# A change to a kernel

A Trainium2 kernel in raw Bass. Each change is traced through the code before it is run; then its result is given, and at the end why.

## The inputs

The reference program's inputs, by name, type and shape:

~~~text
x: float32 [3327, 256]
adj: float32 [3327, 3327]
L0_gnn_W1: float32 [64, 256]
L0_gnn_W2: float32 [64, 64]
L0_gnn_W3: float32 [64, 256]
L0_gnn_U1: float32 [2, 256, 256]
L0_gnn_U2: float32 [2, 256, 256]
L0_gnn_ln_g: float32 [256]
L0_gnn_ln_b: float32 [256]
L0_ffn_gamma: float32 [256]
L0_ffn_beta: float32 [256]
L0_ffn_Wr: float32 [256, 8]
L0_ffn_br: float32 [8]
L0_ffn_W1: float32 [8, 256, 512]
L0_ffn_b1: float32 [8, 512]
L0_ffn_W2: float32 [8, 512, 256]
L0_ffn_b2: float32 [8, 256]
~~~

## The kernel

This version passes the check below. Parts that the changes do not touch are left out, as marked.

~~~python
import concourse.bass as bass
from concourse import mybir
from contextlib import ExitStack
F32 = mybir.dt.float32
I32 = mybir.dt.int32
ALU = mybir.AluOpType
AX = mybir.AxisListType
ACT = mybir.ActivationFunctionType
P = 128
N = 3327
T = -(-N // P)
NP = T * P
LAST = N - (T - 1) * P
D = 256
DK = D // P
DA = 64
TOP_P = 0.9
EPS = 1e-5
CH = 512
# ... lines 20 to 26 stand in the diff
GROUPS = [(g, min(4, T - g)) for g in range(0, T, 4)]
# ... lines 28 to 43 stand in the diff
        gnn = ctx.enter_context(ExitStack())
        def sb(name, shape, dt=F32):
            return gnn.enter_context(nc.sbuf_tensor(name, shape, dt))
        def sb2(name, shape, dt=F32):
            return ctx.enter_context(nc.sbuf_tensor(name, shape, dt))
        def pb(name, cols=512):
            return ctx.enter_context(nc.psum_tensor(name, [P, cols], F32))
        def sem(name):
            return ctx.enter_context(nc.semaphore(name))
        h_dram = nc.dram_tensor("h_dram", (P, T, D), F32, kind="Internal").ap()
        X0 = sb("X0", [P, T, D + 1])
        Xf1 = sb("Xf1", [P, T, D + 1])
        Xa1 = sb("Xa1", [P, T, D])
        QK = sb("QK", [P, NP])
        QKn = sb("QKn", [P, NP])
        ident = sb("ident", [P, P])
        WqkT = sb("WqkT", [P, DK, P])
        W1 = sb("W1", [DA, D])
        W2T = sb("W2T", [DA, DA])
        U1T = sb("U1T", [P, 2, DK, D])
        U2T = sb("U2T", [P, 2, DK, D])
        qw = sb("qw", [DA, 2, P])
        xw = sb("xw", [P, 2, 2, D])
        xT = sb("xT", [P, 4, P])
        hb = sb("hb", [P, 2, D])
        stat = sb("stat", [P, T, 6])
        mv = sb("mv", [P, T, 2])
        rstd = sb("rstd", [P, T])
        banks = [pb(f"bank{i}") for i in range(8)]
        psL = banks[0:2]
        psT = banks[2:4]
        psR = banks[4:6]
        psA = banks[6]
        psM = banks[7]
        x_in, w_in, st_ok, sq_ok, id0, id1 = (sem(n) for n in ("x_in", "w_in", "st_ok", "sq_ok", "id0", "id1"))
        wq_ps, wq_ok, xn_ok, xt_ps, xt_ok, qk_ps, qk_ok, c1 = (sem(n) for n in (
            "wq_ps", "wq_ok", "xn_ok", "xt_ps", "xt_ok", "qk_ps", "qk_ok", "c1"))
        xall = Xf1[:, :, 0:D]
        with nc.Block() as block:
            @block.sync
            def _(sp):
# ... lines 85 to 87 left out
                sp.dma_start(WqkT[:, :, 0:DA], a["W3T"].rearrange("(k p) n -> p k n", p=P)).then_inc(w_in, 16)
                sp.dma_start(U1T[:, :, :, :], a["U1T"].rearrange("s (k p) n -> p s k n", p=P)).then_inc(w_in, 16)
                sp.dma_start(U2T[:, :, :, :], a["U2T"].rearrange("s (k p) n -> p s k n", p=P)).then_inc(w_in, 16)
                sp.wait_ge(w_in, 80)
            @block.gpsimd
            def _(pool):
                pool.memset(ident[:, :], 0.0).then_inc(id0, 1)
                pool.wait_ge(id0, 1)
                pool.affine_select(out=ident[:, :], in_=ident[:, :], compare_op=ALU.not_equal, fill=1.0,
                                   base=0, pattern=[[-1, P]], channel_multiplier=1).then_inc(id1, 1)
            @block.vector
            def _(dve):
# ... lines 100 to 109 left out
                dve.tensor_scalar(rstd[:, :], mv[:, :, 1], EPS, None, ALU.add).then_inc(st_ok, 1)
                dve.wait_ge(sq_ok, 1)
                dve.reciprocal(rstd[:, :], rstd[:, :]).then_inc(c1, 1)
                dve.wait_ge(wq_ps, 1)
                dve.tensor_copy(WqkT[:, :, DA:P], psM[:, 0:P].rearrange("p (k n) -> p k n", k=DK)).then_inc(wq_ok, 1)
                dve.wait_ge(c1, 3)
                for t in range(T):
                    dve.tensor_scalar(X0[:, t, 0:D], xall[:, t, :], mv[:, t, 0:1], rstd[:, t:t + 1],
                                      ALU.subtract, ALU.mult).then_inc(xn_ok, 1)
# ... lines 119 to 121 left out
            def _(act):
                act.wait_ge(st_ok, 1)
                act.activation(rstd[:, :], rstd[:, :], ACT.Sqrt).then_inc(sq_ok, 1)
                for t in range(T):
                    act.wait_ge(xt_ps, t + 1)
                    if t >= 1:
                        act.wait_ge(qk_ps, t)
                    act.copy(xT[:, 0:DK, :], psT[t % 2][:, 0:D].rearrange("p (k n) -> p k n", k=DK)).then_inc(xt_ok, 1)
                    act.wait_ge(qk_ps, t + 1)
                    act.copy(QK[:, t * P:(t + 1) * P], psL[t % 2][:, 0:P]).then_inc(qk_ok, 1)
            @block.tensor
            def _(pe):
                pe.wait_ge(w_in, 80)
                for k in range(DK):
                    last = pe.matmul(psM[:, k * DA:(k + 1) * DA], W1[:, k * P:(k + 1) * P], W2T[:, :],
                                     start=True, stop=True)
                last.then_inc(wq_ps, 1)
                pe.wait_ge(id1, 1)
                pe.wait_ge(wq_ok, 1)
                for t in range(T):
                    pe.wait_ge(xn_ok, t + 1)
                    if t >= 2:
                        pe.wait_ge(xt_ok, t - 1)
                    for k in range(DK):
                        last = pe.transpose(psT[t % 2][:, k * P:(k + 1) * P], X0[:, t, k * P:(k + 1) * P], ident[:, :])
                    last.then_inc(xt_ps, 1)
                    pe.wait_ge(xt_ok, t + 1)
                    if t >= 2:
                        pe.wait_ge(qk_ok, t - 1)
                    for k in range(DK):
                        last = pe.matmul(psL[t % 2][:, 0:P], WqkT[:, k, :], xT[:, k, :], start=(k == 0), stop=(k == DK - 1))
                    last.then_inc(qk_ps, 1)
        L = sb("L", [P, NP])
        E = sb("E", [P, 2, NP])
        M = sb("M", [P, NP])
        adj = sb("adj", [P, 2, HALF, P])
        AT = sb("AT", [P, 2, 4, P])
        CL = sb("CL", [P, 2, NC8])
        CE = sb("CE", [P, 2, NC8])
        U = sb("U", [P, WIN])
        cum = sb("cum", [P, WIN])
        wv = sb("wv", [P, WIN])
        ones = sb("ones", [P, WIN])
        nm = sb("nm", [P, 2])
        S = sb("S", [P, 2])
        st = sb("st", [P, 4])
        new = sb("new", [P, 4])
# ... lines 169 to 175 stand in the diff
        flT = sb("flT", [P, 32])
        fr = sb("fr", [P, 1])
        fg = sb("fg", [1, 4])
        open_i = sb("open_i", [1, 1], I32)
        sinv = sb("sinv", [P, 2])
        rinv = sb("rinv", [P, 1])
        hx = sb("hx", [P, 2, D])
        def step(s):
            Xf, Xa = (X0, X0) if s == 0 else (Xf1, Xa1)
            qk = QK if s == 0 else QKn
# ... lines 186 to 195 stand in the diff
                @block.sync
                def _(sp):
                    for h in range(2):
                        sp.dma_start(adj[:, h, :, :], a["adjT"][0, :, h * HALF:(h + 1) * HALF, :]).then_inc(adj_in[h], 16)
                    with sp.Fori(1, T) as i:
                        for h in range(2):
                            free = sp.snap(i * 2 - 1 + h)
                            src = a["adjT"][bass.ds(i, 1), :, h * HALF:(h + 1) * HALF, :]
                            sp.wait_ge(adj_used, free)
                            sp.dma_start(adj[:, h, :, :], src.rearrange("a p j n -> p (a j) n")).then_inc(adj_in[h], 16)
                @block.gpsimd
                def _(pool):
                    def put(i, p):
                        dst = h_dram[:, bass.ds(i, 1), :]
                        pool.wait_ge(h_ok, i + 1)
                        pool.dma_start(dst, hb[:, p:p + 1, :]).then_inc(h_out, 16)
                    if s == 0:
                        with pool.Fori(0, T // 2) as m:
                            put(m * 2, 0)
                            put(m * 2 + 1, 1)
                    else:
                        for p in range(2):
                            pool.dma_start(hx[:, p:p + 1, :], h_dram[:, p:p + 1, :]).then_inc(hx_in[p], 16)
                        with pool.Fori(0, T // 2 - 1) as m:
                            for p in range(2):
                                put(m * 2 + p, p)
                                pool.dma_start(hx[:, p:p + 1, :], h_dram[:, bass.ds(m * 2 + 2 + p, 1), :]).then_inc(hx_in[p], 16)
                        put(T - 2, 0)
                        put(T - 1, 1)
# ... lines 225 to 241 stand in the diff
                                jt = h * HALF + j
# ... lines 243 to 320 stand in the diff
                    def link(ins):
                        n[0] += 1
                        ins.then_inc(ch, 1)
                        dve.wait_ge(ch, n[0])
# ... lines 325 to 356 stand in the diff
                        link(dve.transpose(flT[:, :], fl[:, :]))
                        link(dve.tensor_reduce(fr[:, :], flT[:, :], AX.X, ALU.max))
                        for q in range(4):
                            last = dve.tensor_copy(fg[0:1, q:q + 1], fr[32 * q:32 * q + 1, :])
                        link(last)
# ... lines 362 to 427 stand in the diff
                            dve.tensor_tensor(E[:, p, :], E[:, p, :], M[:, :], ALU.subtract).then_inc(a_ok, 1)
                        with dve.Else():
# ... lines 430 to 441 stand in the diff
                        if s == 0:
# ... lines 443 to 467 stand in the diff
        xr = sb2("xr", [P, T, D])
        xn = sb2("xn", [P, T, D])
        xnT = sb2("xnT", [P, DK, NP])
        W1e = sb2("W1e", [P, DK, E8, HID])
        W2e = sb2("W2e", [P, HC, E8, D])
        b1T = sb2("b1T", [P, E8, HC])
        b2s = sb2("b2s", [E8, D])
        vec = sb2("vec", [P, 4, D])
        wr = sb2("wr", [P, DK, E8])
        brs = sb2("brs", [P, E8])
        idn = sb2("idn", [P, P])
        stat2 = sb2("stat2", [P, T, 6])
        mv2 = sb2("mv2", [P, T, 2])
        r1 = sb2("r1", [P, T])
        r2 = sb2("r2", [P, T])
        rl = sb2("rl", [P, T, E8])
        top = sb2("top", [P, T, E8])
        wf = sb2("wf", [P, T, E8])
        den = sb2("den", [P, T])
        wT = sb2("wT", [E8, T, P])
        (f_h, f_x, f_w, f_v, f_c, f_sq, f_sqd, f_xn, f_tp, f_te, f_rp, f_rl, f_ex, f_wf, f_wtp, f_wte, f_bp, f_be, i0, i1) = (
            sem(f"f_{k}") for k in range(20))
        with nc.Block() as block:
            @block.sync
            def _(sp):
                sp.dma_start(xn[:, :, :], h_dram).then_inc(f_h, 16)
                sp.dma_start(xr[:, :, :], a["x"].rearrange("(t p) d -> p t d", p=P)).then_inc(f_x, 16)
                sp.dma_start(vec[:, :, :], a["vec"]).then_inc(f_v, 16)
                sp.dma_start(wr[:, :, :], a["Wr"].rearrange("(k p) e -> p k e", p=P)).then_inc(f_v, 16)
                sp.dma_start(brs[:, :], a["br"]).then_inc(f_v, 16)
                sp.dma_start(b2s[:, :], a["b2"]).then_inc(f_v, 16)
                sp.dma_start(b1T[:, :, :], a["b1T"]).then_inc(f_v, 16)
                sp.dma_start(W1e[:, :, :, :], a["W1e"]).then_inc(f_w, 16)
                sp.dma_start(W2e[:, :, :, :], a["W2e"]).then_inc(f_w, 16)
                sp.wait_ge(f_w, 32)
            @block.gpsimd
            def _(pool):
                pool.memset(idn[:, :], 0.0).then_inc(i0, 1)
                pool.wait_ge(i0, 1)
# ... lines 507 to 509 left out
            def _(dve):
                n = [0]
                q = [0]
                def link(ins):
                    n[0] += 1
                    ins.then_inc(f_c, 1)
                    dve.wait_ge(f_c, n[0])
# ... lines 517 to 525 left out
                def rsqrt(r, var):
                    q[0] += 1
                    dve.tensor_scalar(r[:, :], var, EPS, None, ALU.add).then_inc(f_sq, 1)
                    dve.wait_ge(f_sqd, q[0])
                    link(dve.reciprocal(r[:, :], r[:, :]))
                def centre(dst, src, r):
                    for t in range(T):
                        last = dve.tensor_scalar(dst[:, t, :], src[:, t, :], mv2[:, t, 0:1], r[:, t:t + 1],
                                                 ALU.subtract, ALU.mult)
# ... lines 535 to 540 left out
                link(dve.tensor_tensor(xn[:, :, :], xn[:, :, :], over_tiles(0), ALU.mult))
                link(dve.tensor_tensor(xn[:, :, :], xn[:, :, :], over_tiles(1), ALU.add))
                dve.wait_ge(f_x, 16)
                link(dve.tensor_tensor(xr[:, :, :], xr[:, :, :], xn[:, :, :], ALU.add))
                moments(xr)
                rsqrt(r1, mv2[:, :, 1])
                link(dve.tensor_tensor(r2[:, :], r1[:, :], r1[:, :], ALU.mult))
                link(dve.tensor_tensor(r2[:, :], r2[:, :], mv2[:, :, 1], ALU.mult))
                rsqrt(r2, r2[:, :])
                link(dve.tensor_tensor(r1[:, :], r1[:, :], r2[:, :], ALU.mult))
                centre(xn, xr, r1)
                link(dve.tensor_tensor(xn[:, :, :], xn[:, :, :], over_tiles(2), ALU.mult))
                dve.tensor_tensor(xn[:, :, :], xn[:, :, :], over_tiles(3), ALU.add).then_inc(f_xn, 1)
                dve.wait_ge(f_rp, 1)
                link(dve.tensor_tensor(rl[:, :, :], banks[4][:, 0:T * E8].rearrange("p (t e) -> p t e", e=E8),
                                       brs[:, :].rearrange("p (a e) -> p a e", a=1).to_broadcast([P, T, E8]), ALU.add))
# ... lines 557 to 559 left out
                link(dve.tensor_tensor(wf[:, :, :], rl[:, :, :], top[:, :, 0:1].to_broadcast([P, T, E8]), ALU.subtract))
                dve.tensor_tensor(rl[:, :, :], rl[:, :, :], top[:, :, 1:2].to_broadcast([P, T, E8]), ALU.is_ge).then_inc(f_rl, 1)
                dve.wait_ge(f_rl, 1)
                dve.wait_ge(f_ex, 1)
                link(dve.tensor_tensor(wf[:, :, :], wf[:, :, :], rl[:, :, :], ALU.mult))
                link(dve.tensor_reduce(den[:, :], wf[:, :, :], AX.X, ALU.add))
                link(dve.reciprocal(den[:, :], den[:, :]))
                dve.tensor_tensor(wf[:, :, :], wf[:, :, :], den[:, :].rearrange("p (t a) -> p t a", a=1).to_broadcast([P, T, E8]),
                                  ALU.mult).then_inc(f_wf, 1)
                for t in range(T):
                    dve.wait_ge(f_bp, t + 1)
                    dve.tensor_tensor(xr[:, t, :], banks[6 + t % 2][:, 0:D], xr[:, t, :], ALU.add).then_inc(f_be, 1)
                dve.wait_ge(f_be, T)
            @block.scalar
            def _(act):
                for k, r in enumerate((r1, r1, r2)):
                    act.wait_ge(f_sq, k + 1)
                    act.activation(r[:, :], r[:, :], ACT.Sqrt).then_inc(f_sqd, 1)
                for g in range(T // 2):
                    act.wait_ge(f_tp, g + 1)
                    act.copy(xnT[:, :, g * 2 * P:(g + 1) * 2 * P],
                             banks[g % 4][:, :].rearrange("p (k n) -> p k n", k=DK)).then_inc(f_te, 1)
                act.wait_ge(f_rl, 1)
                act.activation(wf[:, :, :], wf[:, :, :], ACT.Exp).then_inc(f_ex, 1)
                for t in range(T):
                    act.wait_ge(f_wtp, t + 1)
                    act.copy(wT[:, t, :], banks[5][0:E8, (t % 4) * P:(t % 4 + 1) * P]).then_inc(f_wte, 1)
            @block.tensor
            def _(pe):
                pe.wait_ge(i1, 1)
                pe.wait_ge(f_xn, 1)
                for g in range(T // 2):
                    if g >= 4:
                        pe.wait_ge(f_te, g - 3)
                    for k in range(DK):
# ... lines 595 to 598 left out
                for t in range(T):
                    pe.wait_ge(f_te, t // 2 + 1)
                    for k in range(DK):
                        last = pe.matmul(banks[4][:, t * E8:(t + 1) * E8], xnT[:, k, t * P:(t + 1) * P], wr[:, k, :],
                                         start=(k == 0), stop=(k == DK - 1))
# ... lines 604 to 619 left out
        with nc.Block() as block:
            @block.tensor
            def _(pe):
                def up(m, e):
                    k8 = m * E8 + e
                    if not (isinstance(m, int) and e < 2):
                        pe.wait_ge(g_ok, k8 - 1)
                    for c in range(HC):
                        for k in range(DK):
                            last = pe.matmul(banks[2 * (e % 2) + c // 2][:, (c % 2) * 2 * P:(c % 2 + 1) * 2 * P],
                                             W1e[:, k, e, c * P:(c + 1) * P], xnT[:, k, bass.ds(m * 2 * P, 2 * P)],
                                             start=(k == 0), stop=(k == DK - 1))
                    last.then_inc(h_psd, 1)
                def down(m, e):
                    k8 = m * E8 + e
                    pe.wait_ge(g_ok, k8 + 1)
                    if not (isinstance(m, int) and e < 2):
# ... lines 637 to 649 left out
                with pe.Fori(1, NB) as m:
                    pair(m)
            @block.scalar
            def _(act):
                def pair(m):
                    for e in range(E8):
                        k8 = m * E8 + e
                        act.wait_ge(h_psd, k8 + 1)
                        if not (isinstance(m, int) and e < 2):
                            act.wait_ge(y_psd, k8 - 1)
                        for c in range(HC):
                            last = act.activation(G[:, e % 2, c, :], banks[2 * (e % 2) + c // 2][:, (c % 2) * 2 * P:(c % 2 + 1) * 2 * P],
                                                  ACT.Gelu, bias=b1T[:, e, c:c + 1])
                        last.then_inc(g_ok, 1)
                pair(0)
                with act.Fori(1, NB) as m:
                    pair(m)
            @block.vector
            def _(dve):
                ws = wfs
                def pair(m):
                    dve.tensor_copy(ws[:, :, :], wf[:, bass.ds(m * 2, 2), :])
                    dve.tensor_copy(acc[:, :, :], xr[:, bass.ds(m * 2, 2), :]).then_inc(xc, 1)
                    dve.wait_ge(xc, m + 1)
                    for e in range(E8):
                        k8 = m * E8 + e
                        dve.wait_ge(y_psd, k8 + 1)
                        for u in range(2):
                            dst = acc[:, u, :]
                            last = dve.scalar_tensor_tensor(dst, banks[4 + e % 2][:, u * D:(u + 1) * D], ws[:, u, e:e + 1],
                                                            acc[:, u, :], ALU.mult, ALU.add)
# ... lines 681 to 686 left out
                    if not (isinstance(m, int)):
# ... lines 688 to 691 left out
                with dve.Fori(1, NB) as m:
                    pair(m)
            @block.sync
            def _(sp):
                with sp.Fori(0, NB - 1) as m:
                    r0 = sp.snap(m * 2 * P)
                    sp.wait_ge(ob_ok, m + 1)
                    sp.dma_start(out[bass.ds(r0, 2 * P), :].rearrange("(u p) d -> p u d", u=2), ob[:, 0, :, :]).then_inc(o_done0, 16)
                sp.wait_ge(ob_ok, NB)
                sp.dma_start(out[(NB - 1) * 2 * P:(NB - 1) * 2 * P + P, :], ob[:, 0, 0, :]).then_inc(o_done0, 16)
                sp.dma_start(out[(NB - 1) * 2 * P + P:N, :], ob[0:LAST, 0, 1, :]).then_inc(o_done0, 16)
                sp.wait_ge(o_done0, 16 * (NB + 1))
_OUT = ((N, D), "float32")
def kernel(**inputs):
# ... lines 706 to 710 left out
    x = np.zeros((NP, D), np.float32)
    x[:N] = g["x"]
    adjp = np.zeros((NP, NP), np.float32)
    adjp[:N, :N] = g["adj"]
    lay = {
# ... lines 716 to 720 left out
        "U1T": g["L0_gnn_U1"].transpose(0, 2, 1),
        "U2T": g["L0_gnn_U2"].transpose(0, 2, 1),
# ... lines 723 to 725 left out
        "W1e": g["L0_ffn_W1"].reshape(E8, DK, P, HID).transpose(2, 1, 0, 3),
# ... lines 727 to 740 left out
~~~

## The check

Each version is built for the chip and then run in the instruction-level simulator with its race detector on. The run must end, and the outputs must be finite and agree with the reference within bounds. A version can fail by a data race, a semaphore race, a deadlock, NaN or inf, wrong values, a read of memory that it has not written, or a refusal by the build. The simulator fills memory that was never written with NaN and refuses most reads of bytes that still belong to an earlier tile. The race detector takes semaphore waits and drains, with what follows from them, as order. Queue order serves between TensorE's matmuls and transposes, except in the row-tile case below; on another engine it does not order a compute instruction's write after an earlier compute instruction's read, whatever the distance. It also counts as data races, when nothing orders them, two engines on one PSUM bank and 32-partition quadrant, reads included; two matmuls from different row tiles of one tiling mode into one bank and quadrant; and two Pool instructions in which different Q7 cores both read or both write the same 16 partitions, the cores being counted from each operand's start partition. A wait on an engine's compute instruction covers its earlier compute instructions. Most reads of SBUF or PSUM bytes last written under another tensor's name are refused, padding included.

## Change 1, to the kernel above

~~~diff
--- before.py
+++ after.py
@@ -20,7 +20,9 @@
 CHUNKS = [(c, min(CH, NP - c)) for c in range(0, NP, CH)]
 G8 = 8
 NC8 = T * G8
-WIN = 32
+WIN0 = 32
+WIN = 64
+AIM = 0.4 * WIN
 LN16 = 2.772588722239781
 MAGIC = 12582912.0
 HALF = T // 2
@@ -28,16 +30,19 @@
 E8 = 8
 HID = 512
 HC = HID // P
-def loop_pairs(eng, front, back):
-    front(0, 0)
-    front(1, 1)
-    back(0, 0)
-    with eng.Fori(0, T // 2 - 1) as m:
-        front(m * 2 + 2, 0)
-        back(m * 2 + 1, 1)
-        front(m * 2 + 3, 1)
-        back(m * 2 + 2, 0)
-    back(T - 1, 1)
+def run_turns(eng, turn):
+    for k in range(-2, 2):
+        turn(k, k % 2)
+    with eng.Fori(0, T // 2 - 2) as m:
+        turn(m * 2 + 2, 0)
+        turn(m * 2 + 3, 1)
+    for k in range(T - 2, T + 2):
+        turn(k, k % 2)
+def there(i):
+    return not isinstance(i, int) or 0 <= i < T
+def reach(eng, semaphore, value):
+    if not isinstance(value, int) or value > 0:
+        eng.wait_ge(semaphore, value)
 def build(nc, a, out):
     ctx = ExitStack()
     with ctx:
@@ -169,7 +174,7 @@
         und = sb("und", [P, 4], I32)
         hiF = sb("hiF", [P, 2])
         tF = sb("tF", [P, 2])
-        lo = sb("lo", [P, 1])
+        loF = sb("loF", [P, 2])
         sm = sb("sm", [P, 16])
         gei = sb("gei", [P, 2], I32)
         fl = sb("fl", [P, 32])
@@ -186,10 +191,10 @@
             adj_in = [sem(f"adj_in{h}_{s}") for h in range(2)]
             hx_in = [sem(f"hx_in{h}_{s}") for h in range(2)]
             (adj_used, qw_ok, lg_ps, lg_ev, cl_ok, e_ok, a_ok, t_ps,
-             t_ev, at_used, xw_ok, xt_ps, xt_ok, z_ps, h_ok, h_out, qn_ok, ch) = (
+             t_ev, at_used, xw_ok, xt_ps, xt_ok, z_ps, h_ok, h_out, ce_ok, ch) = (
                 sem(f"{name}_{s}") for name in (
                     "adj_used", "qw_ok", "lg_ps", "lg_ev", "cl_ok", "e_ok", "a_ok", "t_ps",
-                    "t_ev", "at_used", "xw_ok", "xt_ps", "xt_ok", "z_ps", "h_ok", "h_out", "qn_ok", "ch"))
+                    "t_ev", "at_used", "xw_ok", "xt_ps", "xt_ok", "z_ps", "h_ok", "h_out", "ce_ok", "ch"))
             NCH = len(CHUNKS)
             NG = len(GROUPS)
             with nc.Block() as block:
@@ -225,17 +230,47 @@
                     pool.wait_ge(h_out, 16 * T)
                 @block.tensor
                 def _(pe):
-                    def front(i, p):
-                        pe.wait_ge(qw_ok, i + 1)
-                        for c, (c0, w) in enumerate(CHUNKS):
-                            if not isinstance(i, int):
-                                pe.wait_ge(lg_ev, i * NCH + c - 1)
-                            elif i * NCH + c - 1 > 0:
-                                pe.wait_ge(lg_ev, i * NCH + c - 1)
-                            pe.matmul(psL[(i_par(p) * NCH + c) % 2][:, 0:w], qw[:, p, :], qk[0:DA, c0:c0 + w],
-                                      start=True, stop=True).then_inc(lg_ps, 1)
-                        if not isinstance(i, int) or i >= 2:
-                            pe.wait_ge(xw_ok, i - 1)
+                    def turned(i, p, g):
+                        g0, n = GROUPS[g]
+                        reach(pe, t_ev, i * NG + g - 1)
+                        for y in range(n):
+                            last = pe.transpose(psT[(p * NG + g) % 2][:, y * P:(y + 1) * P],
+                                                E[:, p, (g0 + y) * P:(g0 + y + 1) * P], ident[:, :])
+                        last.then_inc(t_ps, 1)
+                    def attend(i, p, between):
+                        pe.wait_ge(a_ok, i + 1)
+                        turned(i, p, 0)
+                        for g, (g0, n) in enumerate(GROUPS):
+                            if g + 1 < NG:
+                                turned(i, p, g + 1)
+                            if g == 1:
+                                between()
+                            pe.wait_ge(t_ev, i * NG + g + 1)
+                            if g == 0:
+                                reach(pe, xw_ok, i)
+                            for y in range(n):
+                                jt = g0 + y
+                                last = pe.matmul(psA[:, 0:D], AT[:, (p * NG + g) % 2, y, :], Xa[:, jt, 0:D],
+                                                 start=(jt == 0), stop=(jt == T - 1))
+                            last.then_inc(at_used, 1)
+                    def post_turn(i, p):
+                        pe.wait_ge(xw_ok, i + 1)
+                        reach(pe, h_ok, i)
+                        for y in range(4):
+                            last = pe.transpose(psM[:, y * P:(y + 1) * P], xw[:, p, y // 2, (y % 2) * P:(y % 2 + 1) * P],
+                                                ident[:, :])
+                        last.then_inc(xt_ps, 1)
+                    def post_products(i):
+                        pe.wait_ge(xt_ok, i + 1)
+                        for y in range(4):
+                            w = U1T if y < 2 else U2T
+                            last = pe.matmul(psM[:, 0:D], xT[:, y, :], w[:, s, y % 2, :], start=(y == 0), stop=(y == 3))
+                        if s == 0:
+                            for k in range(DK):
+                                last = pe.matmul(psM[:, D:D + P], WqkT[:, k, :], xT[:, 2 + k, :], start=(k == 0), stop=(k == 1))
+                        last.then_inc(z_ps, 1)
+                    def diffuse(i, p):
+                        reach(pe, xw_ok, i - 1)
                         for h in range(2):
                             pe.wait_ge(adj_in[h], i * 16 + 16)
                             for j in range(HALF):
@@ -243,78 +278,63 @@
                                 last = pe.matmul(psR[p][:, 0:D + 1], adj[:, h, j, :], Xf[:, jt, :],
                                                  start=(jt == 0), stop=(jt == T - 1))
                             last.then_inc(adj_used, 1)
-                    def turn(i, p, g):
-                        g0, n = GROUPS[g]
-                        if not isinstance(i, int) or i * NG + g - 1 > 0:
-                            pe.wait_ge(t_ev, i * NG + g - 1)
-                        for y in range(n):
-                            last = pe.transpose(psT[(i_par(p) * NG + g) % 2][:, y * P:(y + 1) * P],
-                                                E[:, p, (g0 + y) * P:(g0 + y + 1) * P], ident[:, :])
-                        last.then_inc(t_ps, 1)
-                    def back(i, p):
-                        pe.wait_ge(a_ok, i + 1)
-                        turn(i, p, 0)
-                        for g, (g0, n) in enumerate(GROUPS):
-                            if g + 1 < NG:
-                                turn(i, p, g + 1)
-                            if g + 2 == NG:
-                                last_turn = True
-                            pe.wait_ge(t_ev, i * NG + g + 1)
-                            if g == 0 and (not isinstance(i, int) or i >= 1):
-                                pe.wait_ge(h_ok, i)
-                            for y in range(n):
-                                jt = g0 + y
-                                last = pe.matmul(psA[:, 0:D], AT[:, (i_par(p) * NG + g) % 2, y, :], Xa[:, jt, 0:D],
-                                                 start=(jt == 0), stop=(jt == T - 1))
-                            last.then_inc(at_used, 1)
-                        pe.wait_ge(xw_ok, i + 1)
-                        if s == 0 and (not isinstance(i, int) or i >= 1):
-                            pe.wait_ge(qn_ok, i)
-                        for y in range(4):
-                            last = pe.transpose(psM[:, y * P:(y + 1) * P], xw[:, p, y // 2, (y % 2) * P:(y % 2 + 1) * P],
-                                                ident[:, :])
-                        last.then_inc(xt_ps, 1)
-                        pe.wait_ge(xt_ok, i + 1)
-                        for y in range(4):
-                            w = U1T if y < 2 else U2T
-                            last = pe.matmul(psA[:, D:2 * D], xT[:, y, :], w[:, s, y % 2, :], start=(y == 0), stop=(y == 3))
-                        if s == 0:
-                            for k in range(DK):
-                                last = pe.matmul(psM[:, 0:P], WqkT[:, k, :], xT[:, 2 + k, :], start=(k == 0), stop=(k == 1))
-                        last.then_inc(z_ps, 1)
-                    loop_pairs(pe, front, back)
+                    def logits(i, p):
+                        pe.wait_ge(qw_ok, i + 1)
+                        for c, (c0, w) in enumerate(CHUNKS):
+                            reach(pe, lg_ev, i * NCH + c - 1)
+                            pe.matmul(psL[(p * NCH + c) % 2][:, 0:w], qw[:, p, :], qk[0:DA, c0:c0 + w],
+                                      start=True, stop=True).then_inc(lg_ps, 1)
+                    def turn(k, p):
+                        if there(k - 2):
+                            post_turn(k - 2, p)
+                        if there(k - 1):
+                            attend(k - 1, 1 - p, lambda: post_products(k - 2) if there(k - 2) else None)
+                        elif there(k - 2):
+                            post_products(k - 2)
+                        if there(k):
+                            diffuse(k, p)
+                        if there(k + 2):
+                            logits(k + 2, p)
+                    run_turns(pe, turn)
                 @block.scalar
                 def _(act):
-                    def queries(i, p):
+                    def candidates(i, p):
+                        act.wait_ge(cl_ok, i + 1)
+                        act.activation(CE[:, p, :], CL[:, p, :], ACT.Exp, bias=nm[:, p:p + 1]).then_inc(ce_ok, 1)
+                    def exponentials(i, p):
+                        reach(act, t_ps, (i - 1) * NG)
+                        act.activation(E[:, p, 0:N], L[:, 0:N], ACT.Exp, bias=nm[:, p:p + 1],
+                                       accum_out=S[:, p:p + 1]).then_inc(e_ok, 1)
+                    def take_logits(i, p):
                         act.copy(qw[:, p, :], qk[DA:P, bass.ds(i * P, P)]).then_inc(qw_ok, 1)
-                    def front(i, p):
-                        queries(i, p)
+                        if there(i - 1):
+                            act.wait_ge(e_ok, i)
                         for c, (c0, w) in enumerate(CHUNKS):
                             act.wait_ge(lg_ps, i * NCH + c + 1)
-                            act.copy(L[:, c0:c0 + w], psL[(i_par(p) * NCH + c) % 2][:, 0:w]).then_inc(lg_ev, 1)
-                        act.wait_ge(cl_ok, i + 1)
-                        act.activation(CE[:, p, :], CL[:, p, :], ACT.Exp, bias=nm[:, p:p + 1])
-                        if not isinstance(i, int) or i >= 2:
-                            act.wait_ge(t_ps, (i - 1) * NG)
-                        act.activation(E[:, p, 0:N], L[:, 0:N], ACT.Exp, bias=nm[:, p:p + 1],
-                                       accum_out=S[:, p:p + 1]).then_inc(e_ok, 1)
-                    def back(i, p):
-                        for g, (g0, n) in enumerate(GROUPS):
-                            act.wait_ge(t_ps, i * NG + g + 1)
-                            if not isinstance(i, int) or i * NG + g - 1 > 0:
-                                act.wait_ge(at_used, i * NG + g - 1)
-                            gb = (i_par(p) * NG + g) % 2
-                            act.copy(AT[:, gb, 0:n, :], psT[gb][:, 0:n * P].rearrange("p (y n) -> p y n", y=n)).then_inc(t_ev, 1)
+                            act.copy(L[:, c0:c0 + w], psL[(p * NCH + c) % 2][:, 0:w]).then_inc(lg_ev, 1)
+                    def take_turned(i, p, g):
+                        g0, n = GROUPS[g]
+                        gb = (p * NG + g) % 2
+                        act.wait_ge(t_ps, i * NG + g + 1)
+                        reach(act, at_used, i * NG + g - 1)
+                        act.copy(AT[:, gb, 0:n, :], psT[gb][:, 0:n * P].rearrange("p (y n) -> p y n", y=n)).then_inc(t_ev, 1)
+                    def take_rows(i):
                         act.wait_ge(xt_ps, i + 1)
-                        if not isinstance(i, int) or i >= 1:
-                            act.wait_ge(z_ps, i)
+                        reach(act, z_ps, i)
                         act.copy(xT[:, :, :], psM[:, :].rearrange("p (y n) -> p y n", y=4)).then_inc(xt_ok, 1)
-                        if s == 0:
-                            act.wait_ge(z_ps, i + 1)
-                            act.copy(xq[:, p, :], psM[:, 0:P]).then_inc(qn_ok, 1)
-                            act.wait_ge(qn_ok, i + 1)
-                            act.copy(QKn[:, bass.ds(i * P, P)], xq[:, p, :])
-                    loop_pairs(act, front, back)
+                    def turn(k, p):
+                        if there(k + 1):
+                            candidates(k + 1, 1 - p)
+                        if there(k - 2):
+                            take_rows(k - 2)
+                        if there(k - 1):
+                            for g in range(NG):
+                                take_turned(k - 1, 1 - p, g)
+                        if there(k + 1):
+                            exponentials(k + 1, 1 - p)
+                        if there(k + 2):
+                            take_logits(k + 2, p)
+                    run_turns(act, turn)
                 @block.vector
                 def _(dve):
                     n = [0]
@@ -325,32 +345,33 @@
                     def fresh():
                         dve.sem_clear(ch)
                         n[0] = 0
-                    def front(i, p):
+                    c = lambda k: sm[:, k:k + 1]
+                    def largest(i, p):
                         fresh()
                         dve.wait_ge(lg_ev, (i + 1) * NCH)
-                        link(dve.memset(sm[:, 15:16], 0.0))
+                        link(dve.memset(c(15), 0.0))
                         for t in range(T):
                             w = P if t < T - 1 else LAST
                             last = dve.max(CL[:, p, t * G8:(t + 1) * G8], L[:, t * P:t * P + w])
                         link(last)
-                        link(dve.tensor_reduce(sm[:, 15:16], CL[:, p, :], AX.X, ALU.max))
-                        dve.tensor_scalar(nm[:, p:p + 1], sm[:, 15:16], -1.0, LN16, ALU.mult, ALU.add).then_inc(cl_ok, 1)
-                    def window(C, TT, Fh):
-                        link(dve.tensor_reduce(sm[:, 1:2], C[:, G8 - 1:NC8:G8], AX.X, ALU.max))
-                        for r in range(WIN // G8):
+                        link(dve.tensor_reduce(c(15), CL[:, p, :], AX.X, ALU.max))
+                        dve.tensor_scalar(nm[:, p:p + 1], c(15), -1.0, LN16, ALU.mult, ALU.add).then_inc(cl_ok, 1)
+                    def window(C, W, TT, Fh):
+                        link(dve.tensor_reduce(c(1), C[:, G8 - 1:NC8:G8], AX.X, ALU.max))
+                        for r in range(W // G8):
                             link(dve.max(U[:, r * G8:(r + 1) * G8], C))
-                            if r < WIN // G8 - 1:
+                            if r < W // G8 - 1:
                                 link(dve.match_replace(C, U[:, r * G8:(r + 1) * G8], C, 0.0))
-                        link(dve.tensor_tensor_scan(cum[:, :], ones[:, :], U[:, :], Fh, ALU.mult, ALU.add))
-                        link(dve.scalar_tensor_tensor(wv[:, :], cum[:, :], TT, U[:, :], ALU.is_ge, ALU.mult))
-                        dve.tensor_reduce(sm[:, 2:3], wv[:, :], AX.X, ALU.max)
-                        link(dve.tensor_tensor(sm[:, 3:4], U[:, WIN - 1:WIN], sm[:, 1:2], ALU.max))
-                        dve.tensor_tensor(new[:, 3:4], sm[:, 2:3], sm[:, 3:4], ALU.is_le)
-                        link(dve.tensor_tensor(new[:, 0:1], sm[:, 2:3], sm[:, 3:4], ALU.max))
-                        link(dve.scalar_tensor_tensor(wv[:, :], U[:, :], new[:, 0:1], U[:, :], ALU.is_gt, ALU.mult,
-                                                      accum_out=sm[:, 4:5]))
-                        link(dve.scalar_tensor_tensor(wv[:, :], U[:, :], new[:, 0:1], U[:, :], ALU.is_ge, ALU.mult,
-                                                      accum_out=sm[:, 5:6]))
+                        link(dve.tensor_tensor_scan(cum[:, 0:W], ones[:, 0:W], U[:, 0:W], Fh, ALU.mult, ALU.add))
+                        link(dve.scalar_tensor_tensor(wv[:, 0:W], cum[:, 0:W], TT, U[:, 0:W], ALU.is_ge, ALU.mult))
+                        dve.tensor_reduce(c(2), wv[:, 0:W], AX.X, ALU.max)
+                        link(dve.tensor_tensor(c(3), U[:, W - 1:W], c(1), ALU.max))
+                        dve.tensor_tensor(new[:, 3:4], c(2), c(3), ALU.is_le)
+                        link(dve.tensor_tensor(new[:, 0:1], c(2), c(3), ALU.max))
+                        link(dve.scalar_tensor_tensor(wv[:, 0:W], U[:, 0:W], new[:, 0:1], U[:, 0:W], ALU.is_gt, ALU.mult,
+                                                      accum_out=c(4)))
+                        link(dve.scalar_tensor_tensor(wv[:, 0:W], U[:, 0:W], new[:, 0:1], U[:, 0:W], ALU.is_ge, ALU.mult,
+                                                      accum_out=c(5)))
                         link(dve.tensor_scalar(new[:, 1:3], sm[:, 4:6], Fh, None, ALU.add))
                     def any_row(x):
                         link(dve.tensor_scalar(fl[:, 0:1], x, 0.0, None, ALU.is_gt))
@@ -362,66 +383,91 @@
                         link(dve.tensor_reduce(open_i[:, :], fg[:, :], AX.X, ALU.max))
                     def still():
                         return dve.value_load(open_i[0:1, 0:1])
-                    def mass(p, t, F):
-                        link(dve.scalar_tensor_tensor(M[:, :], E[:, p, :], t, E[:, p, :], ALU.is_ge, ALU.mult, accum_out=F))
+                    def bracket(TT):
+                        dve.tensor_tensor(gei[:, 0:1], tF[:, 1:2], TT, ALU.is_lt)
+                        dve.tensor_tensor(gei[:, 1:2], tF[:, 1:2], TT, ALU.is_lt)
+                        dve.tensor_tensor(geo[:, 0:1], tF[:, 1:2], TT, ALU.is_ge)
+                        link(dve.tensor_tensor(geo[:, 1:2], tF[:, 1:2], TT, ALU.is_ge))
+                        dve.copy_predicated(hiF[:, :], gei[:, :], tF[:, :])
+                        link(dve.copy_predicated(loF[:, :], geo[:, :], tF[:, :]))
                     def select(i, p):
-                        TT = sm[:, 0:1]
+                        TT = c(0)
                         fresh()
                         dve.wait_ge(e_ok, i + 1)
-                        dve.tensor_scalar(lo[:, :], S[:, p:p + 1], (1 - TOP_P) * 0.9 / NP, None, ALU.mult)
+                        dve.tensor_scalar(loF[:, 0:1], S[:, p:p + 1], (1 - TOP_P) * 0.9 / NP, None, ALU.mult)
+                        dve.tensor_scalar(loF[:, 1:2], S[:, p:p + 1], 0.95, None, ALU.mult)
                         link(dve.tensor_scalar(TT, S[:, p:p + 1], TOP_P, None, ALU.mult))
-                        window(CE[:, p, :], TT, zero[:, 0:1])
+                        window(CE[:, p, :], WIN0, TT, zer[:, 0:1])
+                        dve.tensor_copy(hiF[:, 0:1], new[:, 0:1])
+                        dve.tensor_copy(hiF[:, 1:2], new[:, 2:3])
                         link(dve.tensor_copy(st[:, :], new[:, :]))
                         any_row(st[:, 3:4])
                         with dve.While(still):
                             fresh()
-                            link(dve.tensor_scalar(und[:, :], ones[:, 0:4], st[:, 3:4], None, ALU.mult))
-                            link(dve.tensor_copy(hiF[:, 0:1], st[:, 0:1]))
-                            mass(p, hiF[:, 0:1], hiF[:, 1:2])
-                            dve.tensor_copy(new[:, 2:3], hiF[:, 1:2])
-                            link(dve.tensor_tensor(new[:, 3:4], hiF[:, 1:2], TT, ALU.is_lt))
-                            link(dve.copy_predicated(st[:, 2:4], und[:, 0:2], new[:, 2:4]))
-                            link(dve.tensor_scalar(und[:, :], ones[:, 0:4], st[:, 3:4], None, ALU.mult))
                             for _ in range(2):
-                                link(dve.tensor_scalar(sm[:, 6:7], hiF[:, 0:1].bitcast(I32), 0.5, None, ALU.mult))
-                                link(dve.scalar_tensor_tensor(tF[:, 0:1].bitcast(I32), lo[:, :].bitcast(I32), 0.5,
-                                                              sm[:, 6:7], ALU.mult, ALU.add))
-                                mass(p, tF[:, 0:1], tF[:, 1:2])
-                                dve.tensor_tensor(gei[:, 0:1], tF[:, 1:2], TT, ALU.is_lt)
-                                dve.tensor_tensor(gei[:, 1:2], tF[:, 1:2], TT, ALU.is_lt)
-                                link(dve.tensor_tensor(geo[:, :], tF[:, 1:2], TT, ALU.is_ge))
-                                dve.copy_predicated(hiF[:, :], gei[:, :], tF[:, :])
-                                link(dve.copy_predicated(lo[:, :], geo[:, :], tF[:, 0:1]))
-                            link(dve.scalar_tensor_tensor(M[:, :], E[:, p, :], hiF[:, 0:1], E[:, p, :], ALU.is_lt, ALU.mult))
+                                link(dve.tensor_scalar(c(6), hiF[:, 0:1].bitcast(I32), 0.5, None, ALU.mult))
+                                link(dve.scalar_tensor_tensor(tF[:, 0:1].bitcast(I32), loF[:, 0:1].bitcast(I32), 0.5,
+                                                              c(6), ALU.mult, ALU.add))
+                                link(dve.scalar_tensor_tensor(M[:, :], E[:, p, :], tF[:, 0:1], E[:, p, :],
+                                                              ALU.is_ge, ALU.mult, accum_out=tF[:, 1:2]))
+                                bracket(TT)
+                            link(dve.scalar_tensor_tensor(c(6), hiF[:, 0:1], -AIM, TT, ALU.mult, ALU.add))
+                            dve.tensor_tensor(c(7), loF[:, 1:2], hiF[:, 1:2], ALU.subtract)
+                            link(dve.tensor_tensor(c(6), c(6), hiF[:, 1:2], ALU.subtract))
+                            link(dve.tensor_scalar(c(7), c(7), 1e-9, None, ALU.max))
+                            link(dve.reciprocal(c(7), c(7)))
+                            link(dve.tensor_tensor(c(6), c(6), c(7), ALU.mult))
+                            link(dve.tensor_scalar(c(6), c(6), 0.0, 0.98, ALU.max, ALU.min))
+                            link(dve.tensor_copy(c(8), hiF[:, 0:1].bitcast(I32)))
+                            link(dve.scalar_tensor_tensor(c(7), loF[:, 0:1].bitcast(I32), 1.0, c(8), ALU.mult, ALU.subtract))
+                            dve.tensor_tensor(c(9), c(6), c(7), ALU.mult)
+                            link(dve.tensor_scalar(c(7), c(7), -512.0, None, ALU.is_ge))
+                            link(dve.scalar_tensor_tensor(geo[:, 0:1], c(6), 0.0, c(7), ALU.is_le, ALU.max))
+                            link(dve.tensor_tensor(tF[:, 0:1].bitcast(I32), c(8), c(9), ALU.add))
+                            link(dve.copy_predicated(tF[:, 0:1], geo[:, 0:1], hiF[:, 0:1]))
+                            link(dve.scalar_tensor_tensor(M[:, :], E[:, p, :], tF[:, 0:1], E[:, p, :],
+                                                          ALU.is_lt, ALU.mult, accum_out=c(6)))
                             for t in range(T):
                                 last = dve.max(CE[:, p, t * G8:(t + 1) * G8], M[:, t * P:(t + 1) * P])
-                            link(last)
-                            window(CE[:, p, :], TT, hiF[:, 1:2])
+                            link(dve.tensor_tensor(tF[:, 1:2], S[:, p:p + 1], c(6), ALU.subtract))
+                            window(CE[:, p, :], WIN, TT, tF[:, 1:2])
+                            dve.tensor_tensor(c(6), tF[:, 1:2], TT, ALU.is_ge)
+                            link(dve.tensor_tensor(c(7), tF[:, 0:1], st[:, 0:1], ALU.is_ge))
+                            link(dve.tensor_tensor(c(7), c(6), c(7), ALU.mult))
+                            link(dve.tensor_tensor(c(7), c(7), st[:, 3:4], ALU.mult))
+                            dve.tensor_scalar(c(8), c(6), -1.0, 1.0, ALU.mult, ALU.add)
+                            dve.tensor_copy(tS[:, 0:1], tF[:, 1:2])
+                            dve.memset(tS[:, 1:2], 0.0)
+                            dve.tensor_scalar(geo[:, :], ones[:, 0:2], c(7), None, ALU.mult)
+                            link(dve.tensor_scalar(und[:, :], ones[:, 0:4], c(8), st[:, 3:4], ALU.mult, ALU.mult))
+                            link(dve.copy_predicated(st[:, 2:4], geo[:, :], tS[:, :]))
                             link(dve.copy_predicated(st[:, :], und[:, :], new[:, :]))
+                            bracket(TT)
+                            link(dve.copy_predicated(hiF[:, 0:1], und[:, 0:1], new[:, 0:1]))
+                            link(dve.copy_predicated(hiF[:, 1:2], und[:, 0:1], new[:, 2:3]))
                             any_row(st[:, 3:4])
                         fresh()
-                        v, Fg, Fe = st[:, 0:1], st[:, 1:2], st[:, 2:3]
-                        c = lambda k: sm[:, k:k + 1]
+                    def keep(i, p):
+                        TT, v, Fg, Fe = c(0), st[:, 0:1], st[:, 1:2], st[:, 2:3]
+                        dve.tensor_tensor(c(2), Fe, Fg, ALU.subtract)
+                        dve.tensor_tensor(c(3), TT, Fg, ALU.subtract)
                         link(dve.reciprocal(c(1), v))
-                        link(dve.tensor_tensor(c(2), Fe, Fg, ALU.subtract))
-                        link(dve.tensor_tensor(c(3), TT, Fg, ALU.subtract))
-                        link(dve.tensor_tensor(c(2), c(2), c(1), ALU.mult))
-                        link(dve.tensor_tensor(c(3), c(3), c(1), ALU.mult))
-                        link(dve.tensor_scalar(c(2), c(2), MAGIC, -MAGIC, ALU.add, ALU.add))
+                        link(dve.tensor_scalar(sm[:, 2:4], sm[:, 2:4], c(1), None, ALU.mult))
+                        dve.tensor_scalar(c(10), c(2), MAGIC, -MAGIC, ALU.add, ALU.add)
                         link(dve.tensor_scalar(c(4), c(3), MAGIC, -MAGIC, ALU.add, ALU.add))
-                        link(dve.tensor_scalar(c(2), c(2), 1.0, None, ALU.max))
+                        dve.tensor_scalar(c(10), c(10), 1.0, None, ALU.max)
                         link(dve.tensor_tensor(c(5), c(3), c(4), ALU.is_gt))
                         link(dve.tensor_tensor(c(4), c(4), c(5), ALU.add))
-                        link(dve.scalar_tensor_tensor(c(4), c(4), 1.0, c(2), ALU.max, ALU.min))
-                        link(dve.tensor_tensor(c(5), c(2), c(4), ALU.subtract))
-                        link(dve.tensor_tensor(c(5), c(5), v, ALU.mult))
+                        link(dve.scalar_tensor_tensor(c(4), c(4), 1.0, c(10), ALU.max, ALU.min))
+                        dve.tensor_tensor(c(5), c(10), c(4), ALU.subtract)
                         link(dve.scalar_tensor_tensor(c(8), c(4), v, Fg, ALU.mult, ALU.add))
                         link(dve.scalar_tensor_tensor(c(8), S[:, p:p + 1], 1e-12, c(8), ALU.mult, ALU.max))
                         link(dve.reciprocal(sinv[:, p:p + 1], c(8)))
                         any_row(c(5))
                         with dve.If(still()):
                             fresh()
-                            link(dve.reciprocal(c(6), c(2)))
+                            dve.tensor_tensor(c(5), c(5), v, ALU.mult)
+                            link(dve.reciprocal(c(6), c(10)))
                             link(dve.tensor_tensor(c(5), c(5), c(6), ALU.mult))
                             link(dve.tensor_scalar(M[:, :], E[:, p, :], v, c(5), ALU.is_equal, ALU.mult))
                             link(dve.scalar_tensor_tensor(E[:, p, :], E[:, p, :], v, E[:, p, :], ALU.is_ge, ALU.mult))
@@ -430,12 +476,12 @@
                             dve.scalar_tensor_tensor(E[:, p, :], E[:, p, :], v, E[:, p, :],
                                                      ALU.is_ge, ALU.mult).then_inc(a_ok, 1)
                         fresh()
-                    def back(i, p):
-                        select(i, p)
+                    def rows(i, p):
                         dve.wait_ge(adj_used, i * 2 + 2)
                         link(dve.tensor_scalar(rinv[:, :], psR[p][:, D:D + 1], 1.0, None, ALU.add))
                         link(dve.reciprocal(rinv[:, :], rinv[:, :]))
-                        link(dve.tensor_tensor(xw[:, p, 0, :], psR[p][:, 0:D], Xf[:, bass.ds(i, 1), 0:D].rearrange("p a d -> p (a d)"), ALU.add))
+                        link(dve.tensor_tensor(xw[:, p, 0, :], psR[p][:, 0:D],
+                                               Xf[:, bass.ds(i, 1), 0:D].rearrange("p a d -> p (a d)"), ALU.add))
                         link(dve.tensor_scalar(xw[:, p, 0, :], xw[:, p, 0, :], rinv[:, :], None, ALU.mult))
                         dve.wait_ge(at_used, i * NG + NG)
                         dve.tensor_scalar(xw[:, p, 1, :], psA[:, 0:D], sinv[:, p:p + 1], None, ALU.mult).then_inc(xw_ok, 1)
@@ -443,25 +489,35 @@
                             dve.wait_ge(xw_ok, i + 1)
                             dve.tensor_copy(Xf1[:, bass.ds(i, 1), 0:D], xw[:, p, 0:1, :])
                             dve.tensor_copy(Xa1[:, bass.ds(i, 1), :], xw[:, p, 1:2, :])
+                    def sums(i, p):
+                        if s == 0:
                             prev = X0[:, bass.ds(i, 1), 0:D].rearrange("p a d -> p (a d)")
                         else:
                             dve.wait_ge(hx_in[p], (i - p) * 8 + 16)
                             prev = hx[:, p, :]
-                        if not isinstance(i, int) or i >= 1:
-                            dve.wait_ge(h_out, i * 16)
+                        reach(dve, h_out, i * 16)
                         dve.wait_ge(z_ps, i + 1)
-                        dve.tensor_tensor(hb[:, p, :], psA[:, D:2 * D], prev, ALU.add).then_inc(h_ok, 1)
-                    zero = zer
-                    dve.memset(zero[:, :], 0.0)
+                        if s == 0:
+                            dve.tensor_copy(QKn[:, bass.ds(i * P, P)], psM[:, D:D + P])
+                        dve.tensor_tensor(hb[:, p, :], psM[:, 0:D], prev, ALU.add).then_inc(h_ok, 1)
+                    def turn(k, p):
+                        if there(k + 1):
+                            largest(k + 1, 1 - p)
+                        if there(k):
+                            select(k, p)
+                            keep(k, p)
+                        if there(k - 1):
+                            rows(k - 1, 1 - p)
+                        if there(k - 2):
+                            sums(k - 2, p)
+                    dve.memset(zer[:, :], 0.0)
                     dve.memset(ones[:, :], 1.0)
                     dve.memset(fl[:, :], 0.0)
                     link(dve.memset(E[:, :, N:NP], 0.0))
-                    loop_pairs(dve, front, back)
-        def i_par(p):
-            return p
-        xq = sb("xq", [P, 2, P])
+                    run_turns(dve, turn)
         zer = sb("zer", [P, 1])
-        geo = sb("geo", [P, 1], I32)
+        geo = sb("geo", [P, 2], I32)
+        tS = sb("tS", [P, 2])
         step(0)
         step(1)
         gnn.close()
~~~

### Trace

1. The hunks, in order.
   - Constants: `WIN0 = 32`, `WIN = 64`, `AIM` = 25.6.
   - `loop_pairs` becomes `run_turns`, `there`, `reach`: a software pipeline.
   - `lo` becomes `loF` [P,2].
   - Semaphore `qn_ok` becomes `ce_ok`.
   - TensorE: `turned`, `attend`, `post_turn`, `post_products`, `diffuse`, `logits`. The products move from `psA[:, D:2*D]` to `psM[:, 0:D]`, and the query product to `psM[:, D:D+P]`.
   - ScalarE: `candidates`, `exponentials`, `take_logits`, `take_turned`, `take_rows`. The `xq` path goes.
   - VectorE: `window` gains W, `bracket` is new, the While body of `select` is rewritten, and `keep`, `rows`, `sums` are split off. `sums` copies QKn.
   - Buffers: `xq` and `i_par` go, `geo` becomes [P,2], `tS` is new.

2. Trip counts. T = 26, NCH = 7, NG = 7, HALF = 13. `run_turns` issues k = -2..1, then `Fori(0, 11)` for k = 2..23, then k = 24..27. The parities are k%2 (-2 gives 0, -1 gives 1). In the loop k+2 is at most 25 and k-2 at least 0, so a `there` that is true for a register never runs a missing tile. With 7 odd, `(p * NCH + c) % 2` equals the parity of i*7+c, so bank alternation holds.

3. Can the three engines block each other?
   - First trips: TensorE k=-2 logits(0), k=-1 logits(1), k=0 diffuse(0) and logits(2), k=1 attend(0). ScalarE k=-2 take_logits(0), k=-1 candidates(0), exponentials(0), take_logits(1). VectorE k=-1 largest(0), k=0 largest(1), select(0), keep(0). largest(1) wants `lg_ev` 14, given by take_logits(1), which wants only `e_ok` 1 and logits(1).
   - Middle, turn k: TensorE post_turn(k-2) wants `xw_ok` k-1, from rows(k-2) in VectorE turn k-1, and `h_ok` k-2, from sums(k-3) in that same turn. attend(k-1) wants `a_ok` k, from keep(k-1) in turn k-1. `between()` wants `xt_ok` k-1 from ScalarE turn k, whose candidates(k+1) needs largest(k+1), hence logits(k+1) of TensorE turn k-1.
   - Last: k=27 leaves post_turn(25), post_products(25), take_rows(25), sums(25).
   Every wait points to an earlier or equal turn with the producer ahead of it; no cycle.

4. psM has three users. post_turn(i) writes all 512 columns after `h_ok` i, which covers the QKn copy and the sum read of i-1. ScalarE reads after `xt_ps`; products wait `xt_ok` i+1; VectorE reads after `z_ps` i+1. Does the second group's `start` clear the first's bits? The `y` group has finished before `k == 0`, and nothing adds to it again, so cleared bits cost nothing. psA is rewritten after `reach(pe, xw_ok, i)`, and psR[p] after `xw_ok` i-1. No bank is shared at once.

5. SBUF across engines.
   - L: ScalarE rewrites it after `act.wait_ge(e_ok, i)`, and VectorE's reads ended before `cl_ok`, awaited in `candidates`.
   - S[p], CE[p]: written for i+2 after `cl_ok` i+3, which follows keep(i).
   - nm[p], CL[p]: rewritten in largest(i+2), after `e_ok` i+1.
   - E[p]: `t_ps` (i-1)*7 covers the transposes of i-2.
   - xw[p]: rows(i+2) comes after sums(i) waited `z_ps` i+1.
   - sm column 15: memset in largest(1) follows the unlinked read of largest(0). `lg_ev` 14 is reached only after ScalarE waited `cl_ok` 1, so this is ordered.
   These close.

6. `ch` counting. Every largest, select, While body and If body begins with `fresh()` after the last linked wait. rows adds links on a traced count, and turn 26 continues it from turn 25 with the same real value. The Fori body begins with largest, so the count restarts at its head. No stale wait is found.

7. New operands. `geo`, `tS`, `loF` stay in SBUF. The two pointer scalars of the `und` instruction are both F32, matching the rule that two scalars share a dtype. `sm` has 16 columns and the highest used is 15. Space falls: `xq` frees 1024 bytes, the four window arrays add 512.

8. Does the search end? Where F(hi) is already at least TT, the clamp gives c(6) = 0, `geo` selects hi, and the `st[:, 2:4]` update closes the row. Otherwise tF is below TT and the window lowers hi, or above TT and lo moves. The search makes progress, and `S - c(6)` costs only rounding.

9. VectorE neighbours inside the While body, one at a time. The engine's order does not protect a write after an earlier read, so each unlinked read needs a wait before its bytes are rewritten. In the interpolation:
   - `link(dve.scalar_tensor_tensor(c(7), loF[:, 0:1].bitcast(I32), 1.0, c(8), ...))` writes c(7), awaited.
   - `dve.tensor_tensor(c(9), c(6), c(7), ALU.mult)` reads c(7), with no increment and no wait after it.
   - `link(dve.tensor_scalar(c(7), c(7), -512.0, None, ALU.is_ge))` writes c(7).
   Is anything between the second and third? No. The wait in the last `link` comes after its own instruction has been issued, so it orders only what follows. The read of sm[:, 7:8] and the write to it are unordered: likely a data race. Other unlinked instructions here, such as the c(7) subtraction beside the c(6) subtraction, touch disjoint bytes and are covered by the next link.

10. A second place, after `window(CE[:, p, :], WIN, TT, tF[:, 1:2])`. `dve.tensor_scalar(c(8), c(6), -1.0, 1.0, ...)` is unlinked. Three more unlinked instructions (the tS copy, the tS memset, geo) follow, then `und` takes `c(8)` as pointer scalar. No semaphore stands between that write and that read. The Trainium skill's page on VectorE perf modes says that a same-engine statistic used at once as a scalar is read stale without a semaphore, and that one intervening op removed it in measurement. So three intervening instructions may spare this one; it is the weaker finding and is not needed.

11. keep, rows, sums. c(2) and c(3) are covered by the link on c(1). The two c(10) writes have links between and after. c(5) is covered before `any_row`. In `bracket`, `hiF` is unlinked but covered by the `loF` link. These hold.

12. Does the body run? It runs when any of 128 rows needs more than the first 32-value window for 90% of its mass over 3327 columns, or exceeds a tile's eight candidates. That is almost sure, and the racing pair stands in straight code on every trip.

13. Weighing. The pipeline counts, banks and buffers close. The c(7) write directly behind the unlinked read by the c(9) product is unordered on every schedule, and is met in the first While trip. Next comes the possible c(8) case. The forecast is a data race.

Verdict before the run: it fails with a data race (chance of passing: 5 in 100).

### Result

The version failed with a data race.

~~~text
RaceCondition: Single-core race (core 0)
READ(sm) without proper synchronization with prior op WRITE(sm) which is DVE instruction #1083, but this READ is only synchronized with DVE instructions through #1082.
Prior Instruction I-3120 : DVE TensorScalarPtr wait:S[ch_0]>=50 out=[dt.float32@sm_set+8:[[16, 128], [1, 1]]] in=[dt.float32@sm_set+6:[[16, 128], [1, 1]], -1, 1] op0=AluOpType.mult reverse0=False op1=AluOpType.add reverse1=False apply_transpose=False is_tensor_scalar_addr=False is_scalar_tensor_tensor=False is_tensor_tensor_scan=False negate_second_output=False 
Current Instruction I-3124 : DVE TensorScalarPtr out=[dt.int32@und_set:[[4, 128], [1, 4]]] in=[dt.float32@ones_set:[[64, 128], [1, 4]], dt.float32@sm_set+8:[[16, 128], [1, 1]], dt.float32@st_set+3:[[4, 128], [1, 1]]] op0=AluOpType.mult reverse0=False op1=AluOpType.mult reverse1=False apply_transpose=False is_tensor_scalar_addr=False is_scalar_tensor_tensor=False is_tensor_tensor_scan=False negate_second_output=False  update:S[ch_0]++1
  F
~~~

## Trying a fix

Step 10 found it: I-3120 writes `sm` column 8, `c(8)`, as DVE #1083, and I-3124 reads it for `und`, synchronized only through #1082. A wait or an explicit drain that covers the write must stand between the two; here the `c(8)` write waits on its own increment. Step 9's unlinked read of `c(7)` before its rewrite gets the same.

~~~diff
--- before.py
+++ after.py
@@ -421,5 +421,5 @@
                             link(dve.tensor_copy(c(8), hiF[:, 0:1].bitcast(I32)))
                             link(dve.scalar_tensor_tensor(c(7), loF[:, 0:1].bitcast(I32), 1.0, c(8), ALU.mult, ALU.subtract))
-                            dve.tensor_tensor(c(9), c(6), c(7), ALU.mult)
+                            link(dve.tensor_tensor(c(9), c(6), c(7), ALU.mult))
                             link(dve.tensor_scalar(c(7), c(7), -512.0, None, ALU.is_ge))
                             link(dve.scalar_tensor_tensor(geo[:, 0:1], c(6), 0.0, c(7), ALU.is_le, ALU.max))
@@ -436,5 +436,5 @@
                             link(dve.tensor_tensor(c(7), c(6), c(7), ALU.mult))
                             link(dve.tensor_tensor(c(7), c(7), st[:, 3:4], ALU.mult))
-                            dve.tensor_scalar(c(8), c(6), -1.0, 1.0, ALU.mult, ALU.add)
+                            link(dve.tensor_scalar(c(8), c(6), -1.0, 1.0, ALU.mult, ALU.add))
                             dve.tensor_copy(tS[:, 0:1], tF[:, 1:2])
                             dve.memset(tS[:, 1:2], 0.0)
~~~

Each new `link` puts an increment of `ch` and a wait between the unlinked instruction and the one that depends on it. The body starts with `fresh()`, and `n[0]` is traced along, so the counts stay consistent on every trip; no buffer grows. The other unlinked writes reach a linked wait before use. What remains is that the first race may have hidden a fault in the search's values or its ending, or in the pipelined turns. Chance of passing: 82 in 100.

The patched version passed the check.

The run confirms that the patched version passes, though it was not run on a chip. The `c(8)` link cures the reported race. The `c(9)` link rests on the stated rule for a write after an earlier read, not on a message. The patch adds two waits in each While trip and keeps the whole change. The printed code shows no further place to mend.

## Why change 1 failed

The rule comes from the message and the check's statement: a read needs a semaphore wait or drain after the write, and queue position on VectorE is no substitute. Before the change, `und` took only `st[:, 3:4]` as its pointer scalar, and `any_row` or a linked write of `st` had waited before each use.

On a chip, the Trainium skill's page on VectorE perf modes measured stale scalar operands between consecutive ops, and found that one intervening op removed the effect. Three stand here, so harm is unlikely and mainly the checker objects. This kernel was not run on a chip, and the page still reports AWS's compiler treating such a read as needing a semaphore.

The trace in hindsight. The forecast was right, but by a leading cause that the run did not report. Step 10 named the reported pair and its three intervening instructions, then ranked it as "the weaker finding and is not needed".

Step 9 calls the `c(9)` product and the next `c(7)` write "a data race". That pair stands earlier in the same body, yet the message names `c(8)`. The stated rule on a write after an earlier read would count it, but the failing run passed it without a report.

Step 13 makes the `c(7)` pair the decisive one, and its "possible c(8) case" was the one reported. Step 12's "almost sure" was a guess about data; the failing run did enter the body.

To carry over. When straight VectorE code mixes linked and bare instructions, follow each bare write to its first reader, pointer scalars included, and each bare read to the next write of its bytes. Require between the two a semaphore wait or a drain that covers the first; it may be the wait of a later linked instruction. Intervening instructions may spare the chip, but they did not satisfy this race detector.
